# A change to a kernel

A Trainium2 kernel in Tile. Each change is traced through the code before it is run; then its result is given, and at the end why.

## The inputs

From the reference program:

~~~python
kernel_name = 'mk_sandwich_d1_jaxref_r4_4a7449'
_drawn_inputs = setup_inputs
def setup_inputs(seed: int=0):
    np.random.seed(seed)
    _w = jnp.asarray
    def _L0_attn_setup():
        import jax, jax.numpy as jnp
        import numpy as np
        import math
        HIDDEN = 512
        NUM_HEADS = 16
        HEAD_SIZE = HIDDEN // NUM_HEADS
        BATCH = 2
        SEQ = 512
        key = jax.random.key(seed)
        k_x, k_wq, k_bq, k_wo, k_bo = jax.random.split(key, 5)
        scale_in = 1.0 / math.sqrt(HIDDEN)
        return {'x': jax.random.normal(k_x, (BATCH, SEQ, HIDDEN), dtype=jnp.float32), 'Wqkv': jax.random.normal(k_wq, (HIDDEN, 3 * HIDDEN), dtype=jnp.float32) * scale_in, 'bqkv': jax.random.normal(k_bq, (3 * HIDDEN,), dtype=jnp.float32) * 0.01, 'Wo': jax.random.normal(k_wo, (HIDDEN, HIDDEN), dtype=jnp.float32) * scale_in, 'bo': jax.random.normal(k_bo, (HIDDEN,), dtype=jnp.float32) * 0.01}
    _L0_attn_in = _L0_attn_setup()
    def _L0_ffn_setup():
        import jax, jax.numpy as jnp
        import numpy as np
        ZERO_POINT = 128.0
        def _dequant(wq, scale):
            return (wq.astype(jnp.float32) - ZERO_POINT) * scale[:, None]
        key = jax.random.key(seed)
        ks = jax.random.split(key, 7)
        H, I = (512, 2048)
        B, S = (2, 512)
        hidden_state = jax.random.normal(ks[0], (B, S, H), dtype=jnp.float32)
        gate_w = jax.random.randint(ks[1], (I, H), 0, 64, dtype=jnp.int32)
        up_w = jax.random.randint(ks[2], (I, H), 0, 64, dtype=jnp.int32)
        down_w = jax.random.randint(ks[3], (H, I), 0, 64, dtype=jnp.int32)
        gate_scale = jax.random.uniform(ks[4], (I,), dtype=jnp.float32) * 0.02
        up_scale = jax.random.uniform(ks[5], (I,), dtype=jnp.float32) * 0.02
        down_scale = jax.random.uniform(ks[6], (H,), dtype=jnp.float32) * 0.02
        return {'hidden_state': hidden_state, 'gate_w': gate_w, 'gate_scale': gate_scale, 'up_w': up_w, 'up_scale': up_scale, 'down_w': down_w, 'down_scale': down_scale}
    _L0_ffn_in = _L0_ffn_setup()
    _d = {'L0_attn_x': _L0_attn_in['x'], 'L0_attn_Wqkv': _L0_attn_in['Wqkv'], 'L0_attn_bqkv': _L0_attn_in['bqkv'], 'L0_attn_Wo': _L0_attn_in['Wo'], 'L0_attn_bo': _L0_attn_in['bo'], 'L0_ffn_gate_w': _L0_ffn_in['gate_w'], 'L0_ffn_gate_scale': _L0_ffn_in['gate_scale'], 'L0_ffn_up_w': _L0_ffn_in['up_w'], 'L0_ffn_up_scale': _L0_ffn_in['up_scale'], 'L0_ffn_down_w': _L0_ffn_in['down_w'], 'L0_ffn_down_scale': _L0_ffn_in['down_scale']}
    _x0 = _d['L0_attn_x']
    _d['L0_attn_x'] = jax.random.normal(jax.random.fold_in(jax.random.key(seed), 1), (4, 1024, 512), dtype=_x0.dtype)
    del _x0
    return _d
def setup_inputs(seed=0):
    import zlib
    import numpy as np
    out = dict(_drawn_inputs(seed))
    spreads = {}
    factors = {}
    for name, (base, spread) in spreads.items():
        noise = np.random.default_rng([zlib.crc32(name.encode()), seed]).standard_normal(out[name].shape)
        drawn = base * np.exp(spread * noise) if base else spread * noise
        out[name] = jnp.asarray(drawn.astype(out[name].dtype))
    for name, factor in factors.items():
        out[name] = (out[name] * factor).astype(out[name].dtype)
    return out
~~~

## The kernel

This version passes the check below. Parts that the changes do not touch are left out, as marked.

~~~python
import math
from contextlib import ExitStack
import concourse.bass as bass
import concourse.tile as tile
from concourse import mybir
from concourse.bass import ts
from concourse.masks import make_identity
from concourse._compat import with_exitstack
F32 = mybir.dt.float32
# ... lines 10 to 16 stand in the diff
P = 128
MASKED = -10000.0
ZERO_POINT = 128.0
EPS = 1e-5
EXACT = 4096.0 - ZERO_POINT
@with_exitstack
def tile_attn_ffn_sandwich(
    ctx: ExitStack,
    tc: tile.TileContext,
    x: bass.AP,
    wqkv: bass.AP,
    bqk: bass.AP,
    bv: bass.AP,
    wo: bass.AP,
    bo: bass.AP,
    gate_wt: bass.AP,
    gate_s: bass.AP,
    up_wt: bass.AP,
    up_s: bass.AP,
    down_wt: bass.AP,
    down_s: bass.AP,
    out: bass.AP,
):
    nc = tc.nc
    B, S, H = x.shape
    I = gate_wt.shape[1]
    HC = H // P
    D = 32
    HPB = P // D
    NJ = S // P
    NT = B * NJ
    IC = I // P
    GT = 4
    RSQ = 1.0 / math.sqrt(D)
    keep = ctx.enter_context(tc.tile_pool(name="keep", bufs=1))
    dram = ctx.enter_context(
        tc.tile_pool(name="between", bufs=1, space=bass.MemoryType.DRAM)
    )
# ... lines 55 to 69 stand in the diff
        for i, t in enumerate(tiles):
# ... lines 71 to 78 stand in the diff
            dst, src, mv[:, i, 0:1], mv[:, i, 1:2], ALU.subtract, ALU.mult
        )
    with ExitStack() as actx:
# ... lines 82 to 136 stand in the diff
            cpool.tile([P, 4, HPB], F32, tag=f"least{g}", name=f"least{g}")
            for g in range(S // 512)
        ]
        for g, t in enumerate(least):
            nc.gpsimd.memset(t, -MASKED)
        nc.gpsimd.affine_select(
            out=least[-1], in_=least[-1], compare_op=ALU.is_gt, fill=3.0e38,
            base=4 * P - 1, pattern=[[-P, 4], [0, HPB]], channel_multiplier=-1,
        )
        wide = [
            cpool.tile([P, 4, HPB, D], BF16, tag=f"wide{k}", name=f"wide{k}")
            for k in range(2)
# ... lines 149 to 323 stand in the diff
            nc.vector.tensor_tensor(m, m, least[g], ALU.min)
            w = wide[g % 2]
            nc.vector.tensor_copy(w[:, :, :, 0], m)
# ... lines 327 to 498 stand in the diff
        nc.tensor.transpose(pf[:1, :], most, ident)
        top = p4.tile([1, 1], F32, tag="top", name="top")
        nc.vector.tensor_reduce(top, pf[:1, :], AX.X, ALU.max)
        fits = keep.tile([1, 1], I32, tag="fits", name="fits")
        nc.vector.tensor_scalar(fits, top, EXACT, None, ALU.is_le)
    IB = 256
    def ffn(exact):
        MM = F32R if exact else F32
        with ExitStack() as fctx:
            def pool(name, bufs, **kw):
                return fctx.enter_context(
                    tc.tile_pool(name=name, bufs=bufs, reuse_waits="tile", **kw)
                )
            wpool = pool("f_w", 1)
            spool = pool("f_stage", 2)
            p1 = pool("f_1", 1)
            p2 = pool("f_2", 2)
            p4 = pool("f_4", 4)
            ps_acc = pool("f_acc", 1, space=bass.MemoryType.PSUM)
            ps_gu = pool("f_gu", 4, space=bass.MemoryType.PSUM)
            gs_sb = wpool.tile([P, IC], F32, tag="gs", name="gs_sb")
            us_sb = wpool.tile([P, IC], F32, tag="us", name="us_sb")
            ds_sb = wpool.tile([P, H], F32, tag="ds", name="ds_sb")
            nc.sync.dma_start(gs_sb, gate_s)
            nc.sync.dma_start(us_sb, up_s)
            nc.sync.dma_start(ds_sb, down_s.to_broadcast((P, H)))
            gw, uw, dw = [], [], []
            def load_block(blocks, what, src, shape):
                k = len(blocks)
                raw = spool.tile(shape, I32, tag="raw", name=f"raw_{what}{k}")
                nc.sync.dma_start(raw, src)
                w = wpool.tile(shape, MM, tag=f"{what}{k}", name=f"{what}{k}")
                nc.vector.tensor_scalar_add(w, raw, -ZERO_POINT)
# ... lines 532 to 535 left out
            for k in range(I // IB):
                load_block(gw, "g", gsrc[:, :, ts(k, IB)], [P, HC, IB])
                load_block(uw, "u", usrc[:, :, ts(k, IB)], [P, HC, IB])
                load_block(dw, "d", dsrc[:, ts(k, IB // P), :], [P, IB // P, H])
            held = {}
            def rows_of(t0):
                if t0 not in held:
                    b, j = divmod(t0, NJ)
                    t = p2.tile([P, GT, H], F32, tag="x2", name=f"x2_{t0}")
                    nc.sync.dma_start(
                        t, x2[b, j * P : (j + GT) * P, :].rearrange("(i p) h -> p i h", p=P)
# ... lines 547 to 549 left out
            def layernorm_ffn(t0):
                xnT = [
                    p1.tile([P, HC, GT * P], MM, tag=f"xnT2{k}", name=f"xnT2{k}_{t0}")
                    for k in range(1 + exact)
                ]
                rows = rows_of(t0)
                mv = mean_rstd(p4, rows, f"f{t0}")
                for i, row in enumerate(rows):
                    xn = p2.tile([P, H], F32, tag="xn2", name=f"xn2_{t0 + i}")
                    normalized(xn, row, mv, i)
                    pt = ps_gu.tile([P, HC, P], F32, tag="gu", name=f"xt2_{t0 + i}")
                    for c in range(HC):
                        nc.tensor.transpose(pt[:, c, :], xn[:, ts(c, P)], ident)
                    if exact:
                        nc.scalar.copy(xnT[0][:, :, ts(i, P)], pt)
                        nc.vector.tensor_tensor(
# ... lines 566 to 572 stand in the diff
                acc = [
                    ps_acc.tile([P, H], F32, tag=f"acc{i}", name=f"acc_{t0}_{i}")
                    for i in range(GT)
                ]
                def down(i, h):
                    for t in range(GT):
                        for k, part in enumerate(h):
                            nc.tensor.matmul(
                                acc[t],
                                lhsT=part[:, ts(t, P)],
                                rhs=dw[i * P // IB][:, i % (IB // P), :],
                                start=(i == 0 and k == 0),
                                stop=(i == IC - 1 and k == len(h) - 1),
                            )
                prev = None
                for i in range(IC):
                    pg = ps_gu.tile([P, 512], F32, tag="gu", name=f"pg_{t0}_{i}")
                    pu = ps_gu.tile([P, 512], F32, tag="gu", name=f"pu_{t0}_{i}")
                    for dst, w in ((pg, gw), (pu, uw)):
                        for c in range(HC):
                            for k, part in enumerate(xnT):
                                nc.tensor.matmul(
                                    dst,
                                    lhsT=w[i * P // IB][:, c, ts(i % (IB // P), P)],
                                    rhs=part[:, c, :],
                                    start=(c == 0 and k == 0),
                                    stop=(c == HC - 1 and k == len(xnT) - 1),
                                )
                    s = p2.tile([P, 512], F32, tag="s", name=f"s_{t0}_{i}")
                    nc.scalar.activation(s, pg, AF.Silu, scale=gs_sb[:, i : i + 1])
                    h = p2.tile([P, 512], F32, tag="h", name=f"h_{t0}_{i}")
# ... lines 604 to 606 left out
                    parts = [h]
                    if exact:
                        parts = [
                            p2.tile([P, 512], F32R, tag=f"h{k}", name=f"h{k}_{t0}_{i}")
# ... lines 611 to 616 left out
                    prev = parts
                nxt = layernorm_ffn(t0 + GT) if t0 + GT < NT else None
# ... lines 619 to 622 left out
                mv = mean_rstd(p4, [y[:, i, :] for i in range(GT)], f"y{t0}")
# ... lines 624 to 630 left out
                xnT = nxt
# ... lines 632 to 636 left out
def kernel(**inputs):
# ... lines 638 to 642 left out
    H = x.shape[2]
# ... lines 644 to 661 left out
    arrays, args = {}, []
    for name, v in given.items():
        v = np.ascontiguousarray(v)
        arrays[f"in_{name}"] = v
        args.append(
            nc.dram_tensor(f"in_{name}", v.shape, mybir.dt.from_np(v.dtype), kind="ExternalInput").ap()
        )
    args.append(nc.dram_tensor("out_0", x.shape, F32, kind="ExternalOutput").ap())
# ... lines 670 to 673 left out
~~~

## The check

Each version is built for the chip and then run in the instruction-level simulator with its race detector on. The run must end, and the outputs must be finite and agree with the reference within bounds. A version can fail by a data race, a semaphore race, a deadlock, NaN or inf, wrong values, a read of memory that it has not written, or a refusal by the build. The simulator fills memory that was never written with NaN and refuses most reads of bytes that still belong to an earlier tile. Tile gives a tile its slot at its first write; tiles of one tag take their slots in the order in which the code first writes them, while other ready work may be reordered; a deadlock over slots is found when the kernel is built.

## Change 1, to the kernel above

~~~diff
--- before.py
+++ after.py
@@ -10,7 +10,6 @@
 F32R = mybir.dt.float32r
 BF16 = mybir.dt.bfloat16
 I32 = mybir.dt.int32
-U32 = mybir.dt.uint32
 AF = mybir.ActivationFunctionType
 ALU = mybir.AluOpType
 AX = mybir.AxisListType
@@ -55,15 +54,8 @@
     x2 = dram.tile([B, S, H], F32, tag="x2", name="x2")
     ident = keep.tile([P, P], F32, tag="ident", name="ident")
     make_identity(nc, ident)
-    eps = keep.tile([P, 1], F32, tag="eps", name="eps")
-    nc.vector.memset(eps, EPS)
-    turn = [0]
-    def evacuate(dst, src):
-        turn[0] += 1
-        if turn[0] % 2:
-            nc.scalar.copy(dst, src)
-        else:
-            nc.vector.tensor_copy(dst, src)
+    minus_half = keep.tile([P, 1], F32, tag="minus_half", name="minus_half")
+    nc.gpsimd.memset(minus_half, -0.5)
     def mean_rstd(pool, tiles, name):
         n = len(tiles)
         mv = pool.tile([P, n, 2], F32, tag="mv", name=f"mv_{name}")
@@ -71,8 +63,11 @@
             st = pool.tile([P, 6], F32, tag="st", name=f"st_{name}_{i}")
             nc.vector.bn_stats(st, t)
             nc.vector.bn_aggr(mv[:, i, :], st)
-        nc.scalar.activation(mv[:, :, 1], mv[:, :, 1], AF.Sqrt, bias=eps)
-        nc.vector.reciprocal(mv[:, :, 1], mv[:, :, 1])
+        rs = pool.tile([P, n], F32, tag="rs", name=f"rs_{name}")
+        nc.gpsimd.tensor_scalar_add(rs, mv[:, :, 1], EPS)
+        nc.gpsimd.tensor_tensor(
+            mv[:, :, 1], rs, minus_half.to_broadcast((P, n)), ALU.pow
+        )
         return mv
     def normalized(dst, src, mv, i):
         nc.vector.tensor_scalar(
@@ -82,55 +77,72 @@
         cpool = actx.enter_context(tc.tile_pool(name="a_w", bufs=1))
         p1 = actx.enter_context(tc.tile_pool(name="a_1", bufs=1))
         p2 = actx.enter_context(tc.tile_pool(name="a_2", bufs=2))
+        p3 = actx.enter_context(tc.tile_pool(name="a_3", bufs=3))
         p4 = actx.enter_context(tc.tile_pool(name="a_4", bufs=4))
-        ppt = actx.enter_context(tc.tile_pool(name="a_pt", bufs=6))
+        ppt = actx.enter_context(tc.tile_pool(name="a_pt", bufs=5))
+        ps_st = actx.enter_context(
+            tc.tile_pool(name="a_st", bufs=1, space=bass.MemoryType.PSUM)
+        )
         ps_big = actx.enter_context(
-            tc.tile_pool(name="a_big", bufs=3, space=bass.MemoryType.PSUM)
+            tc.tile_pool(name="a_big", bufs=2, space=bass.MemoryType.PSUM)
         )
         ps_acc = actx.enter_context(
             tc.tile_pool(name="a_acc", bufs=1, space=bass.MemoryType.PSUM)
         )
-        wqkv_sb = cpool.tile([P, HC, 3 * H], F32, tag="wqkv", name="wqkv_sb")
+        wsrc = wqkv.rearrange("(c p) n -> p c n", p=P)
+        wqk = {}
+        def load_wqk(hb):
+            for which in range(2):
+                t = cpool.tile([P, HC, P], F32, tag=f"w{which}{hb}", name=f"w{which}{hb}")
+                o = which * H + hb * P
+                nc.scalar.dma_start(t, wsrc[:, :, o : o + P])
+                wqk[which, hb] = t
+        wv_sb = cpool.tile([P, HC, H], F32, tag="wv", name="wv_sb")
         wo_sb = cpool.tile([P, HC, H], F32, tag="wo", name="wo_sb")
         bqk_sb = cpool.tile([P, 2 * HC], F32, tag="bqk", name="bqk_sb")
         bv_sb = cpool.tile([P, H], F32, tag="bv", name="bv_sb")
         bo_sb = cpool.tile([P, H], F32, tag="bo", name="bo_sb")
-        wsrc = wqkv.rearrange("(c p) n -> p c n", p=P)
-        for part in (2, 0, 1):
-            nc.scalar.dma_start(
-                wqkv_sb[:, :, ts(part, H)], wsrc[:, :, ts(part, H)]
-            )
         nc.scalar.dma_start(bqk_sb, bqk)
+        load_wqk(0)
+        nc.scalar.dma_start(wv_sb, wsrc[:, :, 2 * H :])
         nc.scalar.dma_start(bv_sb, bv.to_broadcast((P, H)))
+        for hb in range(1, HC):
+            load_wqk(hb)
+        nc.scalar.dma_start(wo_sb, wo.rearrange("(c p) n -> p c n", p=P))
         nc.scalar.dma_start(bo_sb, bo.to_broadcast((P, H)))
-        nc.scalar.dma_start(wo_sb, wo.rearrange("(c p) n -> p c n", p=P))
+        bq_sb = cpool.tile([P, HC], F32, tag="bq", name="bq_sb")
+        nc.vector.tensor_scalar_mul(bq_sb, bqk_sb[:, :HC], RSQ)
         ident_bf = cpool.tile([P, P], BF16, tag="ident_bf", name="ident_bf")
         nc.vector.tensor_copy(ident_bf, ident)
-        later = cpool.tile([P, P], F32, tag="later", name="later")
-        nc.gpsimd.memset(later, 1.0)
+        bound = cpool.tile([P, P], F32, tag="bound", name="bound")
+        nc.gpsimd.memset(bound, 3.0e38)
         nc.gpsimd.affine_select(
-            out=later, in_=later, compare_op=ALU.is_gt, fill=0.0, base=0,
-            pattern=[[1, P]], channel_multiplier=-1,
-        )
-        laterT = cpool.tile([P, P], F32, tag="laterT", name="laterT")
-        nc.gpsimd.memset(laterT, 1.0)
+            out=bound, in_=bound, compare_op=ALU.is_ge, fill=MASKED, base=0,
+            pattern=[[-1, P]], channel_multiplier=1,
+        )
+        fromq = cpool.tile([P, P], F32, tag="fromq", name="fromq")
+        nc.gpsimd.memset(fromq, 1.0)
         nc.gpsimd.affine_select(
-            out=laterT, in_=laterT, compare_op=ALU.is_gt, fill=0.0, base=0,
+            out=fromq, in_=fromq, compare_op=ALU.is_ge, fill=0.0, base=0,
             pattern=[[-1, P]], channel_multiplier=1,
         )
-        masked = cpool.tile([P, P], F32, tag="masked", name="masked")
+        above = cpool.tile([P, NJ, NJ], F32, tag="above", name="above")
+        nc.gpsimd.memset(above, 0.0)
+        for c in range(1, NJ):
+            nc.gpsimd.memset(above[:, c, 0:c], 1.0)
+        masked = cpool.tile([P, 1], F32, tag="masked", name="masked")
         nc.gpsimd.memset(masked, MASKED)
-        step = cpool.tile([P, NJ, NJ], F32, tag="step", name="step")
-        nc.gpsimd.memset(step, 0.0)
-        for c in range(1, NJ):
-            nc.gpsimd.memset(step[:, c, 0:c], 1.0)
         ones = cpool.tile([P, D], F32, tag="ones", name="ones")
         nc.gpsimd.memset(ones, 1.0)
         ones_bf = cpool.tile([P, P], BF16, tag="ones_bf", name="ones_bf")
         nc.gpsimd.memset(ones_bf, 1.0)
-        behind = cpool.tile([P, S], F32, tag="behind", name="behind")
+        sel = cpool.tile([P, P], BF16, tag="sel", name="sel")
+        nc.gpsimd.memset(sel, 0.0)
+        for h in range(HPB):
+            nc.gpsimd.memset(sel[h * D : h * D + 3, h * D : (h + 1) * D], 1.0)
+        behind = cpool.tile([P, 512], F32, tag="behind", name="behind")
         nc.gpsimd.iota(
-            behind, pattern=[[-1, S]], base=S - 1, channel_multiplier=0,
+            behind, pattern=[[-1, 512]], base=511, channel_multiplier=0,
             allow_small_or_imprecise_dtypes=True,
         )
         least = [
@@ -149,175 +161,62 @@
         ]
         for t in wide:
             nc.gpsimd.memset(t, 0.0)
-        CB = 1024
         blocks = [
-            src[r * P : (r + 1) * P, k * CB : min((k + 1) * CB, src.shape[1])]
+            src[r * P : (r + 1) * P, k * 512 : (k + 1) * 512]
             for src in (gate_wt, up_wt, down_wt)
             for r in range(src.shape[0] // P)
-            for k in range(-(-src.shape[1] // CB))
+            for k in range(src.shape[1] // 512)
         ]
         greatest = keep.tile([P, len(blocks)], F32, tag="greatest", name="greatest")
-        def look_at_weights():
-            for n, src in enumerate(blocks):
-                raw = p2.tile([P, CB], I32, tag="look", name=f"look_{n}")
-                w = src.shape[1]
-                nc.sync.dma_start(raw[:, :w], src)
+        actx.enter_context(
+            tc.manual_schedule(
+                engines={
+                    mybir.EngineType.PE, mybir.EngineType.Activation,
+                    mybir.EngineType.DVE, mybir.EngineType.Pool,
+                }
+            )
+        )
+        G = S // 512
+        steps = [(b, hb, g) for b in range(B) for hb in range(HC) for g in range(G)]
+        at = {}
+        n_periods = 0
+        for step in steps:
+            at[step] = n_periods
+            n_periods += 4 * (step[2] + 1)
+        LEAD = 9
+        state = {}
+        later = []
+        def maxima(step, jj, k, halves):
+            b, hb, g = step
+            if ("nm", step) not in state:
+                state["nm", step] = p3.tile(
+                    [P, 2, 4, HPB], F32, tag="nm", name=f"nm_{b}_{hb}_{g}"
+                )
+            nm = state["nm", step]
+            qT, kT = state["q", b, hb], state["k", b, hb]
+            j = 4 * g + jj
+            n = min((j + 1) * P - 512 * k, 512)
+            for u in halves:
+                sc = ps_big.tile([P, 2, 512], F32, tag="big", name=f"sc_{b}_{hb}_{j}_{k}_{u}")
+                for h in (2 * u, 2 * u + 1):
+                    nc.tensor.matmul(
+                        sc[:, h % 2, :n],
+                        lhsT=qT[h * D : (h + 1) * D, ts(j, P)],
+                        rhs=kT[h * D : (h + 1) * D, 512 * k : 512 * k + n],
+                        start=True,
+                        stop=True,
+                    )
+                if k == g:
+                    nc.vector.tensor_tensor(
+                        sc[:, :, n - P : n], sc[:, :, n - P : n],
+                        bound.unsqueeze(1).to_broadcast((P, 2, P)), ALU.min,
+                    )
                 nc.vector.tensor_reduce(
-                    greatest[:, n : n + 1], raw[:, :w], AX.X, ALU.max,
-                    apply_absolute_value=True,
-                )
-                yield
-        looks = look_at_weights()
-        state = {}
-        def layernorm_in(b):
-            xnT = p1.tile([P, HC, S], F32, tag="xnT", name=f"xnT_{b}")
-            state["xnT", b] = xnT
-            src = x[b].rearrange("(j p) h -> p j h", p=P)
-            rows = []
-            for j in range(0, NJ, 2):
-                xr = p2.tile([P, 2, H], F32, tag="xr", name=f"xr_{b}_{j}")
-                nc.sync.dma_start(xr, src[:, j : j + 2, :])
-                rows.append(xr)
-                mv = mean_rstd(p4, [xr[:, i, :] for i in range(2)], f"a{b}_{j}")
-                pt = ps_big.tile([P, 2, HC, P], F32, tag="big", name=f"xt_{b}_{j}")
-                for i in range(2):
-                    xn = p2.tile([P, H], F32, tag="xn", name=f"xn_{b}_{j + i}")
-                    normalized(xn, xr[:, i, :], mv, i)
-                    for c in range(HC):
-                        nc.tensor.transpose(pt[:, i, c, :], xn[:, ts(c, P)], ident)
-                for i in range(2):
-                    evacuate(xnT[:, :, ts(j + i, P)], pt[:, i])
-                yield
-        def project_v(b, tiles):
-            xnT = state["xnT", b]
-            if ("v", b) not in state:
-                state["v", b] = p2.tile([P, NJ, H], F32, tag="v", name=f"v_{b}")
-            v = state["v", b]
-            for j0 in tiles:
-                pv = ps_big.tile([P, 2, H], F32, tag="big", name=f"pv_{b}_{j0}")
-                for i in range(2):
-                    for c in range(HC):
-                        nc.tensor.matmul(
-                            pv[:, i, :],
-                            lhsT=xnT[:, c, ts(j0 + i, P)],
-                            rhs=wqkv_sb[:, c, 2 * H : 3 * H],
-                            start=(c == 0),
-                            stop=(c == HC - 1),
-                        )
-                    if i == 0:
-                        yield
-                for i in range(2):
-                    nc.vector.tensor_tensor(v[:, j0 + i, :], pv[:, i, :], bv_sb, ALU.add)
-                yield
-        def project_qk(b, hb):
-            xnT = state["xnT", b]
-            for which in range(2):
-                pq = ps_big.tile([P, S], F32, tag="big", name=f"pq_{b}_{hb}_{which}")
-                for g in range(S // 512):
-                    for c in range(HC):
-                        nc.tensor.matmul(
-                            pq[:, ts(g, 512)],
-                            lhsT=wqkv_sb[:, c, which * H + hb * P : which * H + (hb + 1) * P],
-                            rhs=xnT[:, c, ts(g, 512)],
-                            start=(c == 0),
-                            stop=(c == HC - 1),
-                        )
-                    if g == 0:
-                        yield
-                t = p2.tile([P, S], F32, tag=f"qk{which}", name=f"qk_{b}_{hb}_{which}")
-                bias = bqk_sb[:, which * HC + hb : which * HC + hb + 1]
-                if which == 0:
-                    nc.vector.tensor_scalar(t, pq, bias, RSQ, ALU.add, ALU.mult)
-                else:
-                    nc.scalar.activation(t, pq, AF.Identity, bias=bias)
-                state["qk"[which], b, hb] = t
-                yield
-        def later_v(b, hb):
-            v = state["v", b]
-            pz = ps_big.tile([P, 512], F32, tag="big", name=f"pz_{b}_{hb}")
-            for c in range(1, NJ):
-                nc.tensor.matmul(
-                    pz[:, :NJ],
-                    lhsT=v[:, c, ts(hb, P)],
-                    rhs=step[:, c, :],
-                    start=(c == 1),
-                    stop=(c == NJ - 1),
-                )
-            vz = p2.tile([P, NJ], F32, tag="vz", name=f"vz_{b}_{hb}")
-            nc.vector.tensor_copy(vz, pz[:, :NJ])
-            yield
-            pl = ps_big.tile([P, NJ, P], F32, tag="big", name=f"pl_{b}_{hb}")
-            for j in range(NJ):
-                nc.tensor.matmul(
-                    pl[:, j, :], lhsT=v[:, j, ts(hb, P)], rhs=laterT, start=True, stop=True
-                )
-            vl = p1.tile([P, NJ, P], F32, tag="vl", name=f"vl_{b}_{hb}")
-            nc.vector.tensor_tensor(
-                vl, pl, vz.unsqueeze(2).to_broadcast((P, NJ, P)), ALU.add
-            )
-            state["vl", b, hb] = vl.rearrange("p j n -> p (j n)")
-            yield
-        def project_out(b, tiles):
-            src = x[b].rearrange("(j p) h -> p j h", p=P)
-            dst = x2[b].rearrange("(j p) h -> p j h", p=P)
-            for j0 in tiles:
-                xr = p2.tile([P, 2, H], F32, tag="xr", name=f"xo_{b}_{j0}")
-                nc.sync.dma_start(xr, src[:, j0 : j0 + 2, :])
-                py = ps_big.tile([P, 2, H], F32, tag="big", name=f"py_{b}_{j0}")
-                y = p1.tile([P, 2, H], F32, tag="y", name=f"y_{b}_{j0}")
-                for i in range(2):
-                    for c in range(HC):
-                        nc.tensor.matmul(
-                            py[:, i, :],
-                            lhsT=state["o", b, c][:, ts(j0 + i, P)],
-                            rhs=wo_sb[:, c, :],
-                            start=(c == 0),
-                            stop=(c == HC - 1),
-                        )
-                    if i == 0:
-                        yield
-                for i in range(2):
-                    nc.vector.tensor_tensor(y[:, i, :], py[:, i, :], bo_sb, ALU.add)
-                mv = mean_rstd(p4, [y[:, i, :] for i in range(2)], f"o{b}_{j0}")
-                for i in range(2):
-                    normalized(y[:, i, :], y[:, i, :], mv, i)
-                nc.gpsimd.tensor_tensor(xr, xr, y, ALU.add)
-                nc.sync.dma_start(dst[:, j0 : j0 + 2, :], xr)
-                yield
-        def maxima(b, hb, g):
-            qT, kT = state["q", b, hb], state["k", b, hb]
-            nm = p4.tile([P, 2, 4, HPB], F32, tag="nm", name=f"nm_{b}_{hb}_{g}")
-            for jj in range(4):
-                j = 4 * g + jj
-                for k in range(g + 1):
-                    n = min((j + 1) * P - 512 * k, 512)
-                    sc = [
-                        ps_big.tile([P, 2, 512], F32, tag="big", name=f"sc_{b}_{hb}_{j}_{k}_{u}")
-                        for u in range(2)
-                    ]
-                    for h in range(HPB):
-                        nc.tensor.matmul(
-                            sc[h // 2][:, h % 2, :n],
-                            lhsT=qT[h * D : (h + 1) * D, ts(j, P)],
-                            rhs=kT[h * D : (h + 1) * D, 512 * k : 512 * k + n],
-                            start=True,
-                            stop=True,
-                        )
-                    for u in range(2):
-                        if k == g:
-                            nc.vector.copy_predicated(
-                                sc[u][:, :, n - P : n],
-                                later.bitcast(U32).unsqueeze(1).to_broadcast((P, 2, P)),
-                                masked.unsqueeze(1).to_broadcast((P, 2, P)),
-                            )
-                        nc.vector.tensor_reduce(
-                            nm[:, k, jj, 2 * u : 2 * u + 2], sc[u][:, :, :n],
-                            AX.X, ALU.max, negate=True,
-                        )
-                    yield
-            state["nm"] = nm
-        def shift_rows(b, hb, g):
-            nm = state["nm"]
+                    nm[:, k, jj, 2 * u : 2 * u + 2], sc[:, :, :n], AX.X, ALU.max, negate=True
+                )
+        def shift_parts(step):
+            g = step[2]
+            nm = state["nm", step]
             m = nm[:, 0]
             if g:
                 nc.vector.tensor_tensor(m, m, nm[:, 1], ALU.min)
@@ -327,172 +226,346 @@
             nc.vector.tensor_tensor(m, m, w[:, :, :, 0], ALU.subtract)
             nc.vector.tensor_copy(w[:, :, :, 1], m)
             nc.vector.tensor_tensor(w[:, :, :, 2], m, w[:, :, :, 1], ALU.subtract)
+        def shift_rows(step):
+            b, hb, g = step
+            w = wide[g % 2]
             pm = ps_big.tile([P, 4, P], BF16, tag="big", name=f"pm_{b}_{hb}_{g}")
             for jj in range(4):
                 nc.tensor.transpose(
                     pm[:, jj, :], w[:, jj].rearrange("p h d -> p (h d)"), ident_bf
                 )
-            mT = p2.tile([P, 512], BF16, tag="mT", name=f"mT_{b}_{hb}_{g}")
+            mT = p3.tile([P, 512], BF16, tag="mT", name=f"mT_{b}_{hb}_{g}")
             nc.scalar.copy(mT, pm.rearrange("p j n -> p (j n)"))
-            state["mT"] = mT
-        def masked_part(b, hb, g):
-            mT, vl = state["mT"], state["vl", b, hb]
+            state["mT", step] = mT
+        def masked_part(step):
+            b, hb, g = step
+            mT, vl = state["mT", step], state["vl", b, hb]
             pb = ps_big.tile([P, 512], F32, tag="big", name=f"pb_{b}_{hb}_{g}")
-            for h in range(HPB):
-                nc.tensor.matmul(
-                    pb[h * D : (h + 1) * D, :],
-                    lhsT=ones_bf[h * D : h * D + 3, :D],
-                    rhs=mT[h * D : h * D + 3, :],
-                    start=True,
-                    stop=True,
-                )
+            nc.tensor.matmul(pb, lhsT=sel, rhs=mT, start=True, stop=True)
             w = p1.tile([P, 512], F32, tag="w", name=f"w_{b}_{hb}_{g}")
-            nc.scalar.activation(w, pb, AF.Exp, bias=masked[:, 0:1])
-            nc.gpsimd.tensor_scalar_min(w, w, 1.0)
+            nc.scalar.activation(w, pb, AF.Exp, bias=masked)
+            if g == G - 1:
+                nc.gpsimd.memset(w[:, 511:512], 0.0)
             t1 = p1.tile([P, 512], F32, tag="t1", name=f"t1_{b}_{hb}_{g}")
             t2 = p1.tile([P, 512], F32, tag="t2", name=f"t2_{b}_{hb}_{g}")
-            nc.gpsimd.tensor_tensor(t1, w, vl[:, ts(g, 512)], ALU.mult)
-            nc.gpsimd.tensor_tensor(t2, w, behind[:, ts(g, 512)], ALU.mult)
-            return t1, t2
-        def weights(b, hb, g, c):
-            qT, kT, mT = state["q", b, hb], state["k", b, hb], state["mT"]
+            nc.gpsimd.tensor_tensor(t1, w, vl[:, 512 * g + 1 : 512 * g + 513], ALU.mult)
+            nc.gpsimd.tensor_scalar_add(t2, behind, float(S - 512 * (g + 1)))
+            nc.gpsimd.tensor_tensor(t2, t2, w, ALU.mult)
+            state["extra", step] = t1, t2
+        def weights(step, c, u):
+            b, hb, g = step
+            qT, kT, mT = state["q", b, hb], state["k", b, hb], state["mT", step]
             q0 = max(c * P, 512 * g)
             n = 512 * (g + 1) - q0
-            st = [
-                ps_big.tile([P, 2, 512], F32, tag="big", name=f"st_{b}_{hb}_{g}_{c}_{u}")
-                for u in range(2)
-            ]
-            for h in range(HPB):
+            st = ps_st.tile([P, 2, 512], F32, tag="st", name=f"st_{b}_{hb}_{g}_{c}_{u}")
+            for h in (2 * u, 2 * u + 1):
                 nc.tensor.matmul(
-                    st[h // 2][:, h % 2, :n],
+                    st[:, h % 2, :n],
                     lhsT=ones_bf[h * D : h * D + 3, :],
                     rhs=mT[h * D : h * D + 3, 512 - n :],
                     start=True,
                     stop=False,
                 )
-            for h in range(HPB):
+            for h in (2 * u, 2 * u + 1):
                 nc.tensor.matmul(
-                    st[h // 2][:, h % 2, :n],
+                    st[:, h % 2, :n],
                     lhsT=kT[h * D : (h + 1) * D, ts(c, P)],
                     rhs=qT[h * D : (h + 1) * D, q0 : q0 + n],
                     start=False,
                     stop=True,
                 )
-            got = []
-            for u in range(2):
-                pT = ppt.tile([P, 2, 512], F32, tag="pT", name=f"pT_{b}_{hb}_{g}_{c}_{u}")
-                nc.scalar.activation(pT[:, :, :n], st[u][:, :, :n], AF.Exp)
-                if c >= 4 * g:
-                    nc.gpsimd.affine_select(
-                        out=pT[:, :, :P], in_=pT[:, :, :P], compare_op=ALU.is_ge, fill=0.0,
-                        base=0, pattern=[[0, 2], [1, P]], channel_multiplier=-1,
-                    )
-                got.append(pT)
-            return got
-        def values(b, hb, g, c, pT, po, pd):
+            pT = ppt.tile([P, 2, 512], F32, tag="pT", name=f"pT_{b}_{hb}_{g}_{c}_{u}")
+            nc.scalar.activation(pT[:, :, :n], st[:, :, :n], AF.Exp)
+            if c >= 4 * g:
+                nc.gpsimd.affine_select(
+                    out=pT[:, :, :P], in_=pT[:, :, :P], compare_op=ALU.is_ge, fill=0.0,
+                    base=0, pattern=[[0, 2], [1, P]], channel_multiplier=-1,
+                )
+            state["pT", step, c, u] = pT
+        def values(step, c):
+            b, hb, g = step
             v = state["v", b]
             n = 512 * (g + 1) - max(c * P, 512 * g)
             first, last = c == 0, c == 4 * g + 3
-            for out_, of in ((po, None), (pd, ones)):
+            if first:
+                for t in ("po", "pd"):
+                    state[t] = ps_acc.tile([P, 512], F32, tag=t, name=f"{t}_{b}_{hb}_{g}")
+            pT = [state.pop(("pT", step, c, u)) for u in range(2)]
+            for t in ("po", "pd"):
                 for h in range(HPB):
                     nc.tensor.matmul(
-                        out_[h * D : (h + 1) * D, 512 - n :],
-                        lhsT=v[:, c, hb * P + h * D : hb * P + (h + 1) * D] if of is None else of,
+                        state[t][h * D : (h + 1) * D, 512 - n :],
+                        lhsT=v[:, c, hb * P + h * D : hb * P + (h + 1) * D] if t == "po" else ones,
                         rhs=pT[h // 2][:, h % 2, :n],
                         start=first,
                         stop=last,
                     )
-        def finish(b, hb, g, po, pd, t1, t2):
-            o = state["o", b, hb]
-            nc.vector.tensor_tensor(t2, pd, t2, ALU.add)
-            nc.vector.tensor_tensor(t1, po, t1, ALU.add)
-            nc.vector.reciprocal(t2, t2)
-            nc.gpsimd.tensor_tensor(o[:, ts(g, 512)], t1, t2, ALU.mult)
-        def run(*parts):
-            for part in parts:
-                yield from part
-        def drain(part):
-            for _ in part:
-                pass
-        G = S // 512
-        steps = [(b, hb, g) for b in range(B) for hb in range(HC) for g in range(G)]
-        def lazy(make, *args):
-            yield from make(*args)
-        def filler(b, hb, g):
-            last = hb == HC - 1
-            if g == 0:
-                if not last:
-                    yield from project_qk(b, hb + 1)
-                elif b + 1 < B:
-                    yield from project_qk(b + 1, 0)
-                return
-            if hb == 0 and b > 0:
-                yield from project_out(b - 1, (0, 2))
-            if hb == 1 and b > 0:
-                yield from project_out(b - 1, (4, 6))
-            if hb == 2 and b + 1 < B:
-                yield from layernorm_in(b + 1)
-                yield from project_v(b + 1, (0, 2))
-            if last and b + 1 < B:
-                yield from project_v(b + 1, (4, 6))
-            if not last:
-                yield from later_v(b, hb + 1)
-            elif b + 1 < B:
-                yield from later_v(b + 1, 0)
-        def pieces_of(b, hb, g):
-            if g == 0:
-                return 4
-            n = 2
-            n += 4 if hb < 2 and b > 0 else 0
-            n += 8 if hb == 2 and b + 1 < B else 0
-            n += 4 if hb == 3 and b + 1 < B else 0
-            return n
-        drain(layernorm_in(0))
-        drain(project_qk(0, 0))
-        drain(project_v(0, range(0, NJ, 2)))
-        drain(later_v(0, 0))
-        drain(maxima(0, 0, 0))
-        shift_rows(0, 0, 0)
-        for at, (b, hb, g) in enumerate(steps):
+        def finish(step):
+            b, hb, g = step
             if g == 0:
                 state["o", b, hb] = (p2 if hb == 0 else p1).tile(
                     [P, S], F32, tag=f"o{hb}", name=f"o_{b}_{hb}"
                 )
-            ahead = steps[at + 1] if at + 1 < len(steps) else None
-            lead = maxima(*ahead) if ahead else iter(())
-            n_lead = (4 if ahead[2] == 0 else 8) if ahead else 0
-            fill = filler(b, hb, g)
-            n_fill = pieces_of(b, hb, g)
-            n = 4 * (g + 1)
-            po = ps_acc.tile([P, 512], F32, tag="po", name=f"po_{b}_{hb}_{g}")
-            pd = ps_acc.tile([P, 512], F32, tag="pd", name=f"pd_{b}_{hb}_{g}")
-            done = [0, 0]
-            prev = None
-            extra = None
-            for c in range(n):
-                pT = weights(b, hb, g, c)
-                if c == 0:
-                    extra = masked_part(b, hb, g)
-                while done[0] < min(n_lead, -(-n_lead * (c + 1) // (n - 1))):
-                    next(lead, None)
-                    done[0] += 1
-                if prev is not None:
-                    values(b, hb, g, c - 1, prev, po, pd)
-                while done[1] < n_fill * (c + 1) // n:
-                    next(fill, None)
-                    done[1] += 1
-                if g:
-                    next(looks, None)
-                prev = pT
-            drain(lead)
-            drain(fill)
-            if ahead:
-                nxt = (state["q", ahead[0], ahead[1]],)
-                shift_rows(*ahead)
-            values(b, hb, g, n - 1, prev, po, pd)
-            finish(b, hb, g, po, pd, *extra)
-        drain(looks)
-        drain(project_out(B - 1, range(0, NJ, 2)))
+            o = state["o", b, hb]
+            t1, t2 = state.pop(("extra", step))
+            nc.vector.tensor_tensor(t2, state["pd"], t2, ALU.add)
+            nc.vector.tensor_tensor(t1, state["po"], t1, ALU.add)
+            def divide(k):
+                nc.vector.reciprocal(t2[:, ts(k, P)], t2[:, ts(k, P)])
+                nc.gpsimd.tensor_tensor(
+                    o[:, ts(4 * g + k, P)], t1[:, ts(k, P)], t2[:, ts(k, P)], ALU.mult
+                )
+            for k in range(4):
+                later.append(lambda k=k: divide(k))
+        def ln_load(b, j):
+            xr = p3.tile([P, H], F32, tag="xr", name=f"xr_{b}_{j}")
+            nc.sync.dma_start(xr, x[b, j * P : (j + 1) * P, :])
+            state["xr", b, j] = xr
+        def ln_stats(b, j):
+            state["mv", b, j] = mean_rstd(p4, [state["xr", b, j]], f"a{b}_{j}")
+        def ln_norm(b, j):
+            xn = p2.tile([P, H], F32, tag="xn", name=f"xn_{b}_{j}")
+            normalized(xn, state.pop(("xr", b, j)), state.pop(("mv", b, j)), 0)
+            state["xn", b, j] = xn
+        def ln_turn(b, j):
+            if j == 0:
+                state["xnT", b] = p1.tile([P, HC, S], F32, tag="xnT", name=f"xnT_{b}")
+            xn = state.pop(("xn", b, j))
+            pt = ps_big.tile([P, HC, P], F32, tag="big", name=f"xt_{b}_{j}")
+            for c in range(HC):
+                nc.tensor.transpose(pt[:, c, :], xn[:, ts(c, P)], ident)
+            nc.scalar.copy(state["xnT", b][:, :, ts(j, P)], pt)
+        def project_qk(b, hb, which, q):
+            xnT = state["xnT", b]
+            name = "qk"[which], b, hb
+            if name not in state:
+                state[name] = p3.tile([P, S], F32, tag=f"qk{which}", name=f"qk_{b}_{hb}_{which}")
+            pq = ps_big.tile([P, 256], F32, tag="big", name=f"pq_{b}_{hb}_{which}_{q}")
+            for c in range(HC):
+                nc.tensor.matmul(
+                    pq,
+                    lhsT=wqk[which, hb][:, c, :],
+                    rhs=xnT[:, c, ts(q, 256)],
+                    start=(c == 0),
+                    stop=(c == HC - 1),
+                )
+            t = state[name][:, ts(q, 256)]
+            if which == 0:
+                nc.scalar.activation(t, pq, AF.Identity, bias=bq_sb[:, hb : hb + 1], scale=RSQ)
+            else:
+                nc.scalar.activation(t, pq, AF.Identity, bias=bqk_sb[:, HC + hb : HC + hb + 1])
+        def project_v(b, j, half):
+            xnT = state["xnT", b]
+            if ("v", b) not in state:
+                state["v", b] = p2.tile([P, NJ, H], F32, tag="v", name=f"v_{b}")
+            pv = ps_big.tile([P, 256], F32, tag="big", name=f"pv_{b}_{j}_{half}")
+            for c in range(HC):
+                nc.tensor.matmul(
+                    pv,
+                    lhsT=xnT[:, c, ts(j, P)],
+                    rhs=wv_sb[:, c, ts(half, 256)],
+                    start=(c == 0),
+                    stop=(c == HC - 1),
+                )
+            nc.vector.tensor_tensor(
+                state["v", b][:, j, ts(half, 256)], pv, bv_sb[:, ts(half, 256)], ALU.add
+            )
+        def later_v(b, hb, half):
+            v = state["v", b]
+            if half == 0:
+                state["vl", b, hb] = p1.tile([P, S + 1], F32, tag="vl", name=f"vl_{b}_{hb}")
+                nc.gpsimd.memset(state["vl", b, hb][:, S : S + 1], 0.0)
+            vl = state["vl", b, hb]
+            pl = ps_big.tile([P, 4, P], F32, tag="big", name=f"pl_{b}_{hb}_{half}")
+            for i in range(4):
+                nc.tensor.matmul(
+                    pl[:, i, :], lhsT=v[:, 4 * half + i, ts(hb, P)], rhs=fromq,
+                    start=True, stop=True,
+                )
+            nc.scalar.copy(
+                vl[:, 512 * half : 512 * (half + 1)], pl.rearrange("p i n -> p (i n)")
+            )
+            if half == 0:
+                return
+            by_tile = vl[:, :S].rearrange("p (j n) -> p j n", n=P)
+            z2 = p1.tile([P, NJ, NJ], F32, tag="z2", name=f"z2_{b}_{hb}")
+            nc.vector.tensor_tensor(
+                z2, above.rearrange("p c j -> p j c"),
+                by_tile[:, :, 0].unsqueeze(1).to_broadcast((P, NJ, NJ)), ALU.mult,
+            )
+            z1 = p1.tile([P, NJ], F32, tag="z1", name=f"z1_{b}_{hb}")
+            nc.vector.tensor_reduce(z1, z2, AX.X, ALU.add)
+            nc.gpsimd.tensor_tensor(
+                by_tile, by_tile, z1.unsqueeze(2).to_broadcast((P, NJ, P)), ALU.add
+            )
+        def project_out(b, j, half):
+            if half == 0:
+                xo = p2.tile([P, H], F32, tag="xo", name=f"xo_{b}_{j}")
+                nc.sync.dma_start(xo, x[b, j * P : (j + 1) * P, :])
+                state["y"] = p2.tile([P, H], F32, tag="y", name=f"y_{b}_{j}"), xo
+            y, xo = state["y"]
+            py = ps_big.tile([P, 256], F32, tag="big", name=f"py_{b}_{j}_{half}")
+            for c in range(HC):
+                nc.tensor.matmul(
+                    py,
+                    lhsT=state["o", b, c][:, ts(j, P)],
+                    rhs=wo_sb[:, c, ts(half, 256)],
+                    start=(c == 0),
+                    stop=(c == HC - 1),
+                )
+            nc.vector.tensor_tensor(y[:, ts(half, 256)], py, bo_sb[:, ts(half, 256)], ALU.add)
+            if half == 1:
+                state["ymv", b, j] = mean_rstd(p4, [y], f"o{b}_{j}"), y, xo
+        def store_out(b, j):
+            mv, y, xo = state.pop(("ymv", b, j))
+            normalized(y, y, mv, 0)
+            nc.gpsimd.tensor_tensor(xo, xo, y, ALU.add)
+            nc.sync.dma_start(x2[b, j * P : (j + 1) * P, :], xo)
+        def look(n):
+            raw = p2.tile([P, 512], I32, tag="look", name=f"look_{n}")
+            nc.sync.dma_start(raw, blocks[n])
+            nc.vector.tensor_reduce(
+                greatest[:, n : n + 1], raw, AX.X, ALU.max, apply_absolute_value=True
+            )
+        FULL, TURN, LATER = 1.75, 0.45, 0.9
+        work = []
+        def put(cost, due, ready, f, *args):
+            work.append((cost, due, ready, lambda: f(*args)))
+        def put_qk(b, hb):
+            i = at[b, hb, 0]
+            return [
+                (FULL, i - LEAD, i - 12 - LEAD - 12, project_qk, b, hb, w, q)
+                for q in range(S // 256) for w in range(2)
+            ]
+        def put_ln(b, due):
+            got = []
+            for j in range(NJ + 3):
+                def stage(j=j):
+                    if j < NJ:
+                        ln_load(b, j)
+                    if 0 <= j - 1 < NJ:
+                        ln_stats(b, j - 1)
+                    if 0 <= j - 2 < NJ:
+                        ln_norm(b, j - 2)
+                    if 0 <= j - 3 < NJ:
+                        ln_turn(b, j - 3)
+                got.append((TURN if j >= 3 else 0.1, due, -99, stage))
+            return got
+        def put_v(b, due):
+            return [
+                (FULL, due, -99, project_v, b, j, half) for j in range(NJ) for half in range(2)
+            ]
+        def put_later(b, hb):
+            i = at[b, hb, 0]
+            return [(LATER, i, -99 if hb == 0 and b == 0 else i - 6, later_v, b, hb, half)
+                    for half in range(2)]
+        def put_out(b, tiles, due, ready):
+            got = []
+            for j in tiles:
+                for half in range(2):
+                    def piece(j=j, half=half):
+                        if half == 0 and ("ymv", b, j - 1) in state:
+                            store_out(b, j - 1)
+                        project_out(b, j, half)
+                    got.append((FULL, due, ready, piece))
+            return got
+        def mix(*lists):
+            keyed = [((i + 1) / len(l), k, w) for k, l in enumerate(lists) for i, w in enumerate(l)]
+            return [w for _, _, w in sorted(keyed, key=lambda t: t[:2])]
+        END = n_periods
+        first = put_ln(0, -LEAD) + put_qk(0, 0)
+        for w in first:
+            put(*w)
+        for w in put_v(0, 0) + put_later(0, 0) + put_qk(0, 1):
+            put(*w)
+        for b in range(B):
+            p0 = at[b, 0, 0]
+            if b:
+                for w in mix(put_out(b - 1, range(4, 8), p0 + 14, p0 + 2), put_qk(b, 2)):
+                    put(*w)
+            else:
+                for w in put_qk(b, 2):
+                    put(*w)
+            for w in put_later(b, 1) + put_qk(b, 3):
+                put(*w)
+            if b + 1 < B:
+                for w in put_ln(b + 1, p0 + 26) + mix(
+                    put_v(b + 1, p0 + 46), put_later(b, 2) + put_qk(b + 1, 0)
+                ):
+                    put(*w)
+                for w in put_later(b, 3):
+                    put(*w)
+                for w in mix(
+                    put_out(b, range(4), p0 + 48, p0 + 42), put_qk(b + 1, 1)
+                ) + put_later(b + 1, 0):
+                    put(*w)
+            else:
+                for w in put_later(b, 2) + put_later(b, 3):
+                    put(*w)
+                for w in put_out(b, range(4), END, p0 + 42):
+                    put(*w)
+        todo = [0]
+        def fill(p):
+            spent = 0.0
+            rate, total = 0.0, 0.0
+            for cost, due, ready, f in work[todo[0] :]:
+                total += cost
+                rate = max(rate, total / max(due - p, 1))
+            spare[0] += rate
+            while todo[0] < len(work) and spare[0] >= work[todo[0]][0] / 2:
+                cost, due, ready, f = work[todo[0]]
+                if p < ready:
+                    spare[0] = 0.0
+                    break
+                f()
+                spare[0] -= cost
+                todo[0] += 1
+        spare = [0.0]
+        for _ in range(len(first)):
+            work[todo[0]][3]()
+            todo[0] += 1
+        units = [
+            (step, jj, k) for step in steps for jj in range(4) for k in range(step[2] + 1)
+        ]
+        tiles = [(step, c) for step in steps for c in range(4 * (step[2] + 1))]
+        looks = iter(range(len(blocks)))
+        pending = []
+        for p in range(-LEAD, n_periods + 1):
+            unit = units[p + LEAD] if p + LEAD < len(units) else None
+            now = tiles[p] if 0 <= p < n_periods else None
+            before = tiles[p - 1] if p >= 1 else None
+            for u in range(2):
+                if now:
+                    weights(*now, u)
+                if unit:
+                    maxima(*unit, [1 - u])
+                if later:
+                    later.pop(0)()
+                if u == 0 and before:
+                    values(*before)
+                    if before[1] == 4 * before[0][2] + 3:
+                        finish(before[0])
+            for step in pending:
+                shift_rows(step)
+            pending = []
+            if unit and unit[1] == 3 and unit[2] == unit[0][2]:
+                shift_parts(unit[0])
+                pending.append(unit[0])
+            if now and now[1] == 0:
+                masked_part(now[0])
+            fill(p)
+            if p >= 0 and p % 2:
+                n = next(looks, None)
+                if n is not None:
+                    look(n)
+        assert todo[0] == len(work), (todo, len(work))
+        while later:
+            later.pop(0)()
+        for n in looks:
+            look(n)
+        for w in put_out(B - 1, range(4, 8), 0, 0):
+            w[3]()
+        store_out(B - 1, NJ - 1)
         pf = ps_big.tile([P, P], F32, tag="big", name="pf")
         most = p4.tile([P, 1], F32, tag="most", name="most")
         nc.vector.tensor_reduce(most, greatest, AX.X, ALU.max)
@@ -566,7 +639,7 @@
                             xnT[1][:, :, ts(i, P)], pt, xnT[0][:, :, ts(i, P)], ALU.subtract
                         )
                     else:
-                        evacuate(xnT[0][:, :, ts(i, P)], pt)
+                        nc.scalar.copy(xnT[0][:, :, ts(i, P)], pt)
                 return xnT
             xnT = layernorm_ffn(0)
             for t0 in range(0, NT, GT):
~~~

### Trace

1. Hunks in order.
 - `U32`, `eps` and `evacuate` go; `minus_half` [P,1] arrives.
 - `mean_rstd` uses a Pool add and a Pool `ALU.pow`, with new tag `rs`.
 - Attention pools: `p3` is new, `ppt` goes to 5, `ps_st` has 1 buffer, `ps_big` 2, `ps_acc` 1. Weights are split into `w{which}{hb}` and `wv`.
 - Constants `bound`, `fromq`, `above`, `masked` [P,1], `sel` and `behind` [P,512] replace the old ones.
 - `tc.manual_schedule` names PE, Activation, DVE and Pool. Generators become functions placed by a period loop with `LEAD = 9`.
 - `masked_part` writes `w`, `t1`, `t2`; `finish` defers `divide(k)` through the list `later`. `later_v` makes `vl` [P,S+1].
 - The layer norm, projection and output pieces are queued by `put_*` and `fill`.
 - The ffn copy becomes `nc.scalar.copy`.

2. PSUM space. `st` [P,2,512] F32 is 4096 bytes, 2 banks x 1 buffer. `big` has the same maximum x 2 buffers, 4 banks. `po` and `pd` take 1 bank each. The sum is 2+4+2 = 8, which is exactly what the Trainium skill's PSUM page gives. It fits.

3. Operands. The Pool additions in `mean_rstd`, `masked_part` and `later_v` read `mv`, `rs`, `w`, `vl`, `z1`, all SBUF. Pool never touches PSUM: PSUM is read by `nc.scalar` and `nc.vector` only. The in-place `ALU.min` on `sc` has one PSUM input and `bound` from SBUF, so the skill's limit of one PSUM tensor input holds.

4. Masking values. `bound` keeps 3.0e38 where p - i >= 0 and else is -10000; the minimum then gives the score or at most -10000. `fromq` is 1 where key p >= n, so `vl` at n is a suffix sum from n. `above[:, c, 0:c] = 1` makes `z1[j]` the sum of the totals of tiles c > j. Query q reads `vl[q+1]`: for g=1 the slice is 513:1025 of width 1025, and column 1024 is memset to 0. The last query's `w` is set to 0, so an overflow there is overwritten before it is used. The algebra closes.

5. The mask shift broadcast. `sel` is 1 on rows h*32 to h*32+2, columns h*32 to h*32+31. The other rows of `mT` come from `wide`, memset to 0.0, so they contribute zero. Every row is written before the read, since the transposes cover all 128 columns of `w`.

6. Leads. With B=4, HC=4, G=2, a step lasts 4 periods at g=0 and 8 at g=1. At p=-9..-6 the units of step (0,0,0) run, and `shift_rows` follows at p=-5. Step (0,0,1) has units at p=-5..2, its shift is at p=3, and its weights begin at p=4. `mT` exists before use, and three buffers cover the overlap.

7. Is there a slot cycle on `vl`, a single buffer? `later_v(b, hb+1, 0)` memsets the new tile no earlier than ready = i - 6, where i = at of the next head block. The last reader of the old one, `masked_part(b, hb, 1)`, is at i - 8. The reader precedes the new writer in code. It closes.

8. Is there one on `pT`, `po`, `pd`? At period p the code issues weights(c,0), values(c-1), weights(c,1): three or fewer `pT` tiles are live among 5. `finish` reads `po` and `pd` at the same period as the last `values`, and the next `c == 0` values come one period later. It closes.

9. Is there one on `t1` and `t2`? Both are `p1.tile(...)` with `bufs=1`. Run p=4: `now = tiles[4] = ((0,0,1), 0)` and `before = tiles[3] = ((0,0,0), 3)`.
 - u=0: `weights`, `maxima`; `later` is empty; `values(*before)`; since 3 == 4*0+3, `finish((0,0,0))`. It issues the two DVE adds and appends four `divide(k)`.
 - u=1: `weights`, `maxima`, and `later.pop(0)()` issues divide(0).
 - After the u loop: `now[1] == 0`, so `masked_part((0,0,1))` issues a new `t1` and a new `t2` under the same tags, first written by `nc.gpsimd.tensor_tensor(t1, w, vl[...])` and `nc.gpsimd.tensor_scalar_add(t2, ...)`.
 - p=5, u=0: divide(1); p=5, u=1: divide(2); p=6, u=0: divide(3).

10. Divides 1 to 3 hold `nc.vector.reciprocal(t2[...], t2[...])` and `nc.gpsimd.tensor_tensor(o[...], t1[...], t2[...], ALU.mult)` on the OLD tiles. The old `t1` therefore has Pool readers that come after the new `t1`'s first write in code order. The single slot is released only after all accessors of the old tile. The new write on Pool needs that release; the release needs divide(3) on Pool.

11. Could reordering rescue it? The block enters `tc.manual_schedule(engines={... Pool})`, naming PE, Activation, DVE and Pool. Its body is not printed; by its name and argument those engines keep the code's order. Then the Pool queue has the new `t1` write ahead of divide(1), (2), (3). The Trainium skill calls GpSimd's queue strict FIFO, so nothing behind can run first. The wait closes on itself.

12. Does any other arrangement of this first trip avoid it? `later` gets its four entries in the same period as `masked_part`, and just one pop lies between them. The same happens at each step boundary: p=12 for step (0,1,0), and so on to the last step. No boundary is free. The preamble needs nothing from `t1`, so the cycle first arises at p=4.

13. Remaining places, briefly. `o` tiles are written in divides before the `put_out` ready points (p0+42, p0+2 of the next batch), after the last divide involved. In `fill`, pacing by `due` was not computed for all trips; a late piece could be a missing `state` key at build, which is only possible. `xn`, `y` and `xo` have two buffers and are consumed within one piece or the next.

14. Weighing. Space, legality and masking close. The `t1`/`t2` cycle is present at every step boundary and rests only on the manual order of Pool. It would be found while slots are assigned, before values or races matter. The forecast is a deadlock over the single `t1` slot.

Verdict before the run: it deadlocks (chance of passing: 7 in 100).

### Result

The version deadlocked.

~~~text
DeadlockException: Deadlock detected!
Tile xo_0_2_2972 (needed by I-2973, InstDMACopy from kernel.py::404) is waiting for a slot of tag 'xo' of pool 'a_2' (bufs=2); all of that tag's slots are held by xo_0_0_2789, xo_0_1_2866.
Tile xr_1_3_1397 (needed by I-1398, InstDMACopy from kernel.py::322) is waiting for a slot of tag 'xr' of pool 'a_3' (bufs=3); all of that tag's slots are held by xr_1_0_1375, xr_1_1_1377, xr_1_2_1386.
Tile t1_0_0_1_827 (needed by I-829, InstTensorTensor from kernel.py::251) is waiting for a slot of tag 't1' of pool 'a_1' (bufs=1); all of that tag's slots are held by t1_0_0_0_615.
Tile look_6_1276 (needed by I-1277, InstDMACopy from kernel.py::426) is waiting for a slot of tag 'look' of pool 'a_2' (bufs=2); all of that tag's slots are held by look_4_1088, look_5_1176.
Tile vl_0_1_1030 (needed by I-1037, InstTensorCopy from kernel.py::385) is waiting for a slot of tag 'vl' of pool 'a_1' (bufs=1); all of that tag's slots are held by vl_0_0_544.
If the tiles on a line above must be live at the same time, raise bufs= for their tag or give some of them another tag.
  line 743, in kernel: with tile.TileContext(nc) as tc:
~~~

## Trying a fix

Steps 9 to 11 found it: t1_0_0_1 waits while t1_0_0_0 owes three divides. masked_part must follow all four. By the same slip project_qk(0, 3) precedes the last weights on qk_0_0, and store_out never runs for tile 7 of batches 0 to 2.

~~~diff
--- before.py
+++ after.py
@@ -435,5 +435,5 @@
             i = at[b, hb, 0]
             return [
-                (FULL, i - LEAD, i - 12 - LEAD - 12, project_qk, b, hb, w, q)
+                (FULL, i - LEAD, i - 25, project_qk, b, hb, w, q)
                 for q in range(S // 256) for w in range(2)
             ]
@@ -468,4 +468,6 @@
                             store_out(b, j - 1)
                         project_out(b, j, half)
+                        if half == 1 and j == NJ - 1:
+                            store_out(b, j)
                     got.append((FULL, due, ready, piece))
             return got
@@ -552,5 +554,5 @@
                 shift_parts(unit[0])
                 pending.append(unit[0])
-            if now and now[1] == 0:
+            if now and now[1] == 2:
                 masked_part(now[0])
             fill(p)
@@ -566,5 +568,4 @@
         for w in put_out(B - 1, range(4, 8), 0, 0):
             w[3]()
-        store_out(B - 1, NJ - 1)
         pf = ps_big.tile([P, P], F32, tag="big", name="pf")
         most = p4.tile([P, 1], F32, tag="most", name="most")
~~~

divide(3) is issued in period 6 before masked_part, and finish follows in period 8. The old vl is read in period i - 6, just before fill may replace it. Point i - 25 lies after the last weights on the oldest qk tile. Each tile 7 now reaches x2. No space is added. The new ready point shifts fill's pacing, not simulated for all batches, so a late piece or another hidden slot cycle is the risk; passing is more likely than not. Chance of passing: 73 in 100.

The patched version passed the check.

The run confirms that the patched version passes the check; it was not run on a chip. The patch cures the cycle by moving `masked_part` two periods later, which gives up that much of its lead before `finish`. "masked_part must follow all four" is too strong: a second buffer for `t1` and `t2` would also close it. The period given for `finish` is wrong: the `masked_part` of period 6 belongs to step (0,0,1), whose tiles fill periods 4 to 11, so its `finish` comes in period 12, not 8. The order still holds. That `project_qk(0, 3)` came too early, and the `store_out` fault, no run tested alone.

## Why change 1 failed

A single slot passes on only after all accessors of its old tile, so deferred readers must not stand behind the new tile's first write in an engine's kept order. The rule is Tile's release, together with the code's order; the body of `tc.manual_schedule` is not printed, but the message fits that order being kept. Before the change, `finish` issued every read of `t1` and `t2` before the next `masked_part`.

On a chip. The build stops while the instructions are being ordered, so no program exists and nothing reaches a chip.

The trace in hindsight. Steps 9 and 10 decided it: the one pop before `masked_part`, and three remaining Pool readers behind the new write. The message supports the reading in step 11.

Step 13 is false: "`xn`, `y` and `xo` have two buffers and are consumed within one piece or the next". `y` and `xo` of tile j are made in its half-0 piece and stored by the half-0 piece of tile j+1, two pieces later. Tile 7 of batches 0, 1 and 2 has no such piece, and the closing `store_out(B - 1, NJ - 1)` serves only batch 3. Rows 896 to 1023 of `x2` in three batches would stay unwritten before `rows_of` loads them. The trace missed that second fault, and no run showed it alone; the patched version does not have it.

Step 13 also named only a missing key as the danger of the pacing in `fill`. A piece placed too early can close a slot cycle, and the three slots of `qk0` and `qk1` were not checked. The failing version allowed `project_qk` from i - 33, while `weights` reads the tiles of the head block three back until period i - 25; the patched version waits for that period, in which `fill` comes after `weights`.

To carry over. When work that reads a tile is deferred through a list on engines held to code order, find the last deferred reader and the later tile that takes the same slot: the next of the tag with one buffer, the third next with three while the two between still hold theirs. If the reader is issued before that tile's first write, the wait for that slot alone closes no cycle. If not, check that neither the reader nor anything it waits for stands behind that write in an engine's kept order. Check also that every deferred store has a later piece that issues it, the last tile of each batch included.
